# Mamba block and six-layer windowed-attention transformer with adaptive layer norm

A Trainium2 kernel in raw Bass, and a series of changes to it. Each change is traced through the code, then its result is given.

The kernel runs a Mamba block over two sequences and then six transformer layers with attention in windows of 32. The attention is a software pipeline of NSTEPS = 384 units. In step n, `project` works on unit n, `qk_transposed` on n-3, `scores` on n-5, `p_transposed` on n-6, `values` on n-7 and `out_transposed` on n-8, and the step functions are followed here in the order in which each engine's block lists them. The tensor engine writes the eight banks of `ps`, the scalar and vector engines read them into SBUF, and the GPSIMD engine rotates and scales queries and keys. Each result raises a semaphore once per unit (the shifted copies of V raise one of `v_sh` by 32), and within the pipeline reads and reuses of a bank or buffer are ordered by waits on those counts or, between the tensor engine's own matmuls and transposes, by its program order.

## The inputs

The reference program's inputs, by name, type and shape:

~~~text
L0_attn_resid: float32 [2, 1024, 128]
L0_attn_norm_w: float32 [128]
L0_attn_skip_w: float32 [256, 128]
L0_attn_in_w: float32 [256, 128]
L0_attn_conv_w: float32 [256, 1, 4]
L0_attn_conv_b: float32 [256]
L0_attn_Wd1: float32 [64, 256]
L0_attn_Wd2_w: float32 [256, 64]
L0_attn_Wd2_b: float32 [256]
L0_attn_WB: float32 [16, 256]
L0_attn_WC: float32 [16, 256]
L0_attn_A_log: float32 [256, 16]
L0_attn_W_D: float32 [256]
L0_attn_out_w: float32 [128, 256]
L0_ffn_Wqkv: float32 [6, 128, 3072]
L0_ffn_q_scale: float32 [6, 64]
L0_ffn_k_scale: float32 [6, 64]
L0_ffn_Wo: float32 [6, 1024, 128]
L0_ffn_ln_g: float32 [6, 128]
L0_ffn_ln_b: float32 [6, 128]
L0_ffn_W1: float32 [6, 128, 682]
L0_ffn_b1: float32 [6, 682]
L0_ffn_W2: float32 [6, 341, 128]
L0_ffn_b2: float32 [6, 128]
L0_c: float32 [2, 128]
L0_wmod: float32 [128, 768]
~~~

## The kernel

This version passes the check below. Parts that the changes do not touch are left out, as marked.

~~~python
from contextlib import ExitStack
import numpy as np
import concourse.bass as bass
from concourse import mybir
F32 = mybir.dt.float32
BF16 = mybir.dt.bfloat16
ALU = mybir.AluOpType
ACT = mybir.ActivationFunctionType
AX = mybir.AxisListType
P = 128
B, L, D = 2, 1024, 128
T = B * L
TILES = T // P
CH = 512
NCH = T // CH
E, N, DDELTA, DCONV = 256, 16, 64, 4
HALVES = E // P
EPS = 1e-5
DEPTH, HEADS, DH, WIN = 6, 16, 64, 32
INNER = HEADS * DH
PAIRS = HEADS // 2
STEP = 256
PHASE = PAIRS * L // STEP
NSTEPS = PHASE * B * 6
EXP_LN, GELU, SILU = 6, 10, 18
U_WO, U_MEAN, U_VAR, U_FFN, U_TAB = (6, 9), (7, 11), (8, 12), 15, 20
DI = int(D * 4 * 2 / 3)
MT = [(0, 128), (128, 128), (256, DI - 256)]
PAD = WIN
FAR = 1e30
LN_SCALE = 2.0 ** 16
NVEC = 9
def wait(eng, sem, value):
    if isinstance(value, int) and value <= 0:
        return
    eng.wait_ge(sem, value)
def load_set(nc, act, k):
    act.add_instruction(mybir.InstLoadActFuncSet(name=nc.get_next_instruction_name(), act_func_set_id=k))
def bcast_last(ap, n):
    return ap.unsqueeze(len(ap.shape)).to_broadcast(list(ap.shape) + [n])
def mamba_block(nc, d, keep):
    with ExitStack() as ctx:
        def sb(name, shape, dt=F32):
            return ctx.enter_context(nc.sbuf_tensor(name, shape, dt))
        def sem(name):
            return ctx.enter_context(nc.semaphore(name))
# ... lines 47 to 50 left out
        XN = sb("XN", [P, B, DCONV - 1 + L])
        scr = sb("scr", [P, 10, L])
        XC = sb("XC", [P, HALVES, T])
        DL = sb("DL", [P, HALVES, T])
        U = sb("U", [P, HALVES, T])
        SK = sb("SK", [P, HALVES, T])
        MID = sb("MID", [DDELTA + 2 * N, T])
# ... lines 58 to 70 left out
        BQ = [scr[:, 0, :], scr[:, 1, :], scr[:, 2, :], scr[:, 3, :]]
        DU = [scr[:, 4, :], scr[:, 5, :]]
        HS = [scr[:, 6, :], scr[:, 7, :]]
        HC = [scr[:, 8, :], scr[:, 9, :]]
        AEP = ps[:, 0:2, :].rearrange("p a b -> p (a b)")
        B_rows = nc.dram_tensor("B_rows", (N, T), F32).ap()
        x_in = SK[:].rearrange("p h t -> p (h t)")[:, 0:T].rearrange("p (n m) -> p n m", m=D)
        CEN = U[:, 0, :].rearrange("p (c m) -> p c m", m=CH)
        DEV = U[:, 1, :].rearrange("p (c m) -> p c m", m=CH)
        RST = DL[:, 0, :].rearrange("p (c m) -> p c m", m=CH)
        RMS = DL[:, 1, :].rearrange("p (c m) -> p c m", m=CH)
        SOFT = scr[:, 6:10, :].rearrange("p a (k m) -> p (a k) m", m=CH)
        MASK = scr[:, 4, 0:4 * P]
# ... lines 84 to 107 left out
        def chunk(t, c):
            return t[:, c * CH:(c + 1) * CH]
        def modcol(j, b):
            return MOD[:, j, b:b + 1]
        def xn_cols(c, tap=DCONV - 1):
            lo = (c % 2) * CH + tap
            return XN[:, c // 2, lo:lo + CH]
        block = ctx.enter_context(nc.Block())
        @block.sync
        def _(sp):
            for c in range(NCH):
                sp.dma_start(x_in[:, 4 * c:4 * c + 4, :], d["x"][:, 4 * c:4 * c + 4, :]).then_inc(ld_x[c], 16)
            sp.dma_start(cT[:], d["cT"]).then_inc(ld_mod, 16)
            sp.dma_start(w_mod[:], d["wmod"]).then_inc(ld_mod, 16)
            for dst, src in ((norm_w[:], d["norm_w"]), (w_in[:], d["in_wT"]), (w_tap[:], d["conv_rows"]),
                             (w_skip[:], d["skip_wT"])):
                sp.dma_start(dst, src).then_inc(ld_in, 16)
            for dst, src in ((cols[:], d["cols"]), (w_cat[:], d["w_cat"]), (w_d2[:], d["Wd2T"]),
                             (a_log[:], d["A_log"]), (w_out[:], d["out_wT"])):
                sp.dma_start(dst, src).then_inc(ld_w, 16)
            sp.dma_start(QKS[:], d["qks"]).then_inc(ld_qks, 16)
            sp.dma_start(MASK, d["mask"]).then_inc(ld_mask, 16)
            def fetch(b, n, k):
                src = B_rows[bass.ds(n, 1), b * L:(b + 1) * L].to_broadcast([P, L])
                sp.dma_start(BQ[k], src).then_inc(b_in[k], 16)
            def spill(b):
                sp.wait_ge(mid, 2 * b + 2)
                half = slice(b * L, (b + 1) * L)
                sp.dma_start(B_rows[:, half], MID[DDELTA:DDELTA + N, half]).then_inc(b_out[b], 16)
            spill(0)
            sp.wait_ge(b_out[0], 16)
            for n in range(4):
                fetch(0, n, n)
            spill(1)
            sp.wait_ge(b_out[1], 16)
            sp.dma_start(TC[0][:], d["tcos"]).then_inc(ld_tab, 16)
            sp.dma_start(TS[0][:], d["tsin"]).then_inc(ld_tab, 16)
            for t in range(3):
                sp.dma_start(W[:, :, t, :], d["Wqkv"][0, :, t * INNER:(t + 1) * INNER]
                             .rearrange("p (i m) -> p i m", i=PAIRS)).then_inc(ld_w0, 16)
            with sp.Fori(1, N // 4) as m:
                for k in range(4):
                    sp.wait_ge(du, (4 * m + (k - 3)) * HALVES)
                    fetch(0, 4 * m + k, k)
            with sp.Fori(0, N // 4) as m:
                for k in range(4):
                    sp.wait_ge(du, (4 * m + (N + k - 3)) * HALVES)
                    fetch(1, 4 * m + k, k)
            for k in range(4):
                sp.wait_ge(b_in[k], 16 * B * N // 4)
            for c in range(NCH):
                sp.wait_ge(ld_x[c], 16)
            sp.wait_ge(ld_mod, 32)
            sp.wait_ge(ld_in, 64)
            sp.wait_ge(ld_w, 80)
            sp.wait_ge(ld_qks, 16)
            sp.wait_ge(ld_mask, 16)
            sp.wait_ge(ld_tab, 32)
            sp.wait_ge(ld_w0, 48)
        @block.tensor
        def _(pe):
# ... lines 169 to 174 left out
            def mean(c):
                pe.wait_ge(s_xt, c + 1)
                wait(pe, cen, c - 1)
                nc.tensor.matmul(ps[:, 2 + c % 2, :], ones[:], chunk(XT, c), start=True, stop=True).then_inc(mean_ps, 1)
            def var(c):
                pe.wait_ge(sq, c + 1)
                wait(pe, lnv, c)
                nc.tensor.matmul(ps[:, 4, :], ones[:], DEV[:, c, :], start=True, stop=True).then_inc(var_ps, 1)
            def square(c):
                pe.wait_ge(r_sq, c + 1)
                wait(pe, r_ln, c)
                nc.tensor.matmul(ps[:, 5, :], ones[:], DEV[:, c, :], start=True, stop=True).then_inc(r_ps, 1)
            def conv(c, h, bank):
                pe.wait_ge(xn, c + 1)
# ... lines 189 to 192 left out
            def skips(c, h, bank):
                nc.tensor.matmul(ps[:, bank, :], w_skip[:, h * P:(h + 1) * P], xn_cols(c),
                                 start=True, stop=True).then_inc(skip_ps, 1)
            def cat(c, bank):
                pe.wait_ge(xc, 2 * c + 2)
# ... lines 198 to 201 left out
            def rate(c, h, bank):
                pe.wait_ge(mid, c + 1)
                nc.tensor.matmul(ps[:, bank, :], w_d2[:, h * P:(h + 1) * P], MID[0:DDELTA, c * CH:(c + 1) * CH],
                                 start=True, stop=True).then_inc(dl_ps, 1)
            pe.wait_ge(s_id, 1)
            turn(0)
# ... lines 208 to 307 left out
            def mean2(c):
                pe.wait_ge(x_new, c + 1)
                pe.wait_ge(y_d, B * HALVES)
                nc.tensor.matmul(ps[:, 4 + c, :], ones[:], chunk(XRES, c), start=True, stop=True).then_inc(m2_ps, 1)
            def var2(c):
                pe.wait_ge(sq2, c + 1)
                nc.tensor.matmul(ps[:, c, :], ones[:], DEV[:, c, :], start=True, stop=True).then_inc(v2_ps, 1)
            pe.wait_ge(scan, B * N * HALVES)
            out(0)
# ... lines 317 to 328 left out
        def _(act):
            def turned(c):
                act.wait_ge(s_xtp, c + 1)
                nc.scalar.copy(chunk(XT, c), ps[:, c % 2, :]).then_inc(s_xt, 1)
            def deviation(c):
                act.wait_ge(cen, c + 1)
                nc.scalar.activation(DEV[:, c, :], CEN[:, c, :], ACT.Square).then_inc(sq, 1)
            def inverse(c):
                act.wait_ge(var_ps, c + 1)
                nc.scalar.activation(RST[:, c, :], ps[:, 4, :], ACT.Ln, bias=epsc[:]).then_inc(lnv, 1)
                act.wait_ge(lnv, c + 1)
                nc.scalar.activation(RST[:, c, :], RST[:, c, :], ACT.Exp, scale=-0.5).then_inc(rstd, 1)
            def power(c):
                act.wait_ge(hh, c + 1)
                nc.scalar.activation(DEV[:, c, :], chunk(H1, c), ACT.Square).then_inc(r_sq, 1)
            def level(c):
                act.wait_ge(r_ps, c + 1)
                nc.scalar.activation(RMS[:, c, :], ps[:, 5, :], ACT.Ln, bias=epsc[:]).then_inc(r_ln, 1)
                act.wait_ge(r_ln, c + 1)
                nc.scalar.activation(RMS[:, c, :], RMS[:, c, :], ACT.Exp, scale=-0.5).then_inc(r_rstd, 1)
            def silu(c, h, bank):
                act.wait_ge(conv_ps, 2 * c + h + 1)
                nc.scalar.activation(chunk(XC[:, h, :], c), ps[:, bank, :], ACT.Silu,
                                     bias=cols[:, h, 0:1]).then_inc(xc, 1)
            def gate_in(c, h, bank):
                act.wait_ge(skip_ps, 2 * c + h + 1)
                nc.scalar.activation(chunk(SK[:, h, :], c), ps[:, bank, :], ACT.Silu).then_inc(skip, 1)
            def middle(c, bank):
                act.wait_ge(cat_ps, c + 1)
                nc.scalar.copy(chunk(MID, c), ps[0:DDELTA + 2 * N, bank, :]).then_inc(mid, 1)
            def soft(c, banks):
                for h in range(HALVES):
                    n = 2 * c + h
                    act.wait_ge(dl_ps, n + 1)
                    nc.scalar.activation(SOFT[:, n, :], ps[:, banks[h], :], ACT.Abs,
                                         bias=cols[:, h, 1:2]).then_inc(sp_abs, 1)
                act.wait_ge(sp_abs, 2 * c + 2)
                both = SOFT[:, 2 * c:2 * c + 2, :]
# ... lines 367 to 417 left out
            def decay(b, n, h):
                t = (b * N + n) * HALVES + h
                wait(act, scan, t)
                nc.scalar.activation(AEP, DL[:, h, b * L:(b + 1) * L], ACT.Exp,
                                     scale=a_neg[:, h, bass.ds(n, 1)]).then_inc(ae, 1)
# ... lines 423 to 430 left out
            def deviation2(c):
                act.wait_ge(cen2, c + 1)
                nc.scalar.activation(DEV[:, c, :], CEN[:, c, :], ACT.Square).then_inc(sq2, 1)
            def inverse2(c):
                act.wait_ge(v2_ps, c + 1)
                nc.scalar.activation(RST[:, c, :], ps[:, c, :], ACT.Ln, bias=epsc[:]).then_inc(lnv2, 1)
                act.wait_ge(lnv2, c + 1)
                nc.scalar.activation(RST[:, c, :], RST[:, c, :], ACT.Exp, scale=-0.5).then_inc(rstd2, 1)
            def upper(c):
                act.wait_ge(z2, c + 1)
                nc.scalar.activation(XS[0:D // 2, c // 2, PAD + (c % 2) * CH:PAD + (c % 2 + 1) * CH],
                                     CEN[0:D // 2, c, :], ACT.Identity, bias=MOD[0:D // 2, 3, c // 2:c // 2 + 1],
                                     scale=MOD[0:D // 2, 4, c // 2:c // 2 + 1]).then_inc(xs_ready, 1)
# ... lines 444 to 456 left out
        def _(dve):
            def centre(c):
                dve.wait_ge(mean_ps, c + 1)
                nc.vector.tensor_tensor(CEN[:, c, :], chunk(XT, c), ps[:, 2 + c % 2, :], ALU.subtract).then_inc(cen, 1)
            def scaled(c):
                dve.wait_ge(rstd, c + 1)
                dve.wait_ge(sq, c + 1)
                nc.vector.tensor_tensor(CEN[:, c, :], CEN[:, c, :], RST[:, c, :], ALU.mult).then_inc(z, 1)
            def normed(c):
                dve.wait_ge(r_rstd, c + 1)
                dve.wait_ge(hh, c + 1)
                nc.vector.tensor_tensor(xn_cols(c), chunk(H1, c), RMS[:, c, :], ALU.mult).then_inc(xn, 1)
            centre(0)
            dve.wait_ge(s_mod, 1)
# ... lines 471 to 482 left out
            for i, j in enumerate((2, 5)):
                nc.vector.tensor_scalar(gtmp[:, i, 0, :], MOD[:, j, :], 0.0, 2.0, ALU.is_ge, ALU.mult).then_inc(s_modf, 1)
                nc.vector.scalar_tensor_tensor(gtmp[:, i, 1, :], MOD[:, j, :], -1.0, MOD[:, j, :],
                                               ALU.mult, ALU.max).then_inc(s_modf, 1)
            dve.wait_ge(s_modf, 6)
            nc.vector.tensor_scalar(gtmp[:, :, 1, :], gtmp[:, :, 1, :], 0.25, None, ALU.max).then_inc(s_modf, 1)
            dve.wait_ge(s_modf, 7)
            for i, j in enumerate((2, 5)):
                nc.vector.scalar_tensor_tensor(MOD[:, j, :], gtmp[:, i, 0, :], -1.0, gtmp[:, i, 1, :],
                                               ALU.add, ALU.mult).then_inc(s_modf, 1)
            dve.wait_ge(s_aexp, 1)
            nc.vector.tensor_scalar(a_neg[:], a_neg[:], -1.0, None, ALU.mult).then_inc(s_aneg, 1)
            def relu(c, banks):
                for h in range(HALVES):
# ... lines 497 to 516 left out
            def do_scan(b, n, h):
# ... lines 518 to 520 left out
                wait(dve, hc, t - 1)
                nc.vector.tensor_tensor_scan(HS[h], AEP, DU[h], 0.0, ALU.mult, ALU.add).then_inc(scan, 1)
            def do_hc(b, n, h):
                t = (b * N + n) * HALVES + h
# ... lines 525 to 527 left out
                nc.vector.tensor_tensor(HC[h], HS[h], ps[:, 2:4, :].rearrange("p a b -> p (a b)"),
                                        ALU.mult).then_inc(hc, 1)
            for b in range(B):
                def one(n, b=b):
# ... lines 532 to 542 left out
                for h in range(HALVES):
                    dve.wait_ge(yacc, (b + 1) * N * HALVES - 1 + h)
                    v = XC[:, h, b * L:(b + 1) * L]
                    nc.vector.scalar_tensor_tensor(v, v, cols[:, h, 2:3],
                                                   ps[:, 4 + 2 * h:6 + 2 * h, :].rearrange("p a b -> p (a b)"),
                                                   ALU.mult, ALU.add).then_inc(y_d, 1)
            def residual(c):
                dve.wait_ge(o_ps, c + 1)
                nc.vector.tensor_tensor(chunk(H1, c), chunk(H1, c), ps[:, c, :], ALU.add).then_inc(o_h, 1)
                dve.wait_ge(o_h, c + 1)
                nc.vector.scalar_tensor_tensor(chunk(XRES, c), chunk(H1, c), modcol(2, c // 2), chunk(XT, c),
                                               ALU.mult, ALU.add).then_inc(x_new, 1)
            def centre2(c):
                dve.wait_ge(m2_ps, c + 1)
# ... lines 557 to 560 left out
            def scaled2(c):
                dve.wait_ge(rstd2, c + 1)
                dve.wait_ge(sq2, c + 1)
                nc.vector.tensor_tensor(CEN[:, c, :], CEN[:, c, :], RST[:, c, :], ALU.mult).then_inc(z2, 1)
            dve.wait_ge(s_modf, 9)
            residual(0)
# ... lines 567 to 578 left out
        def _(pool):
            nc.gpsimd.memset(ident[:], 0.0).then_inc(s_id0, 1)
            pool.wait_ge(s_id0, 1)
            nc.gpsimd.affine_select(out=ident[:], in_=ident[:], compare_op=ALU.not_equal, fill=1.0, base=0,
# ... lines 583 to 585 left out
            nc.gpsimd.memset(XN[:, :, 0:DCONV - 1], 0.0).then_inc(s_pads, 1)
            nc.gpsimd.memset(XS[:, :, 0:PAD + 1], 0.0).then_inc(s_pads, 1)
            pool.wait_ge(ld_in, 64)
            nc.gpsimd.tensor_scalar(w_in[:], w_in[:], norm_w[:, 0:1], None, ALU.mult).then_inc(s_fold, 1)
            nc.gpsimd.tensor_scalar(w_skip[:], w_skip[:], norm_w[:, 0:1], None, ALU.mult).then_inc(s_taps, 1)
            pool.wait_ge(s_fold, 1)
            pool.wait_ge(s_pads, 2)
            nc.gpsimd.tensor_tensor(w_tap[:], w_tap[:], w_in[:].unsqueeze(1).to_broadcast([P, DCONV, E]),
                                    ALU.mult).then_inc(s_taps, 1)
            pool.wait_ge(s_modf, 2)
            for c in range(NCH):
                pool.wait_ge(z, c + 1)
                nc.gpsimd.tensor_scalar(chunk(H1, c), CEN[:, c, :], modcol(1, c // 2), modcol(0, c // 2),
                                        ALU.mult, ALU.add).then_inc(hh, 1)
            pool.wait_ge(ld_mask, 16)
            pool.wait_ge(s_id, 1)
# ... lines 602 to 606 left out
            def drives(c, h):
# ... lines 608 to 611 left out
                nc.gpsimd.tensor_tensor(u, DL[:, h, c * CH:(c + 1) * CH], XC[:, h, c * CH:(c + 1) * CH],
                                        ALU.mult).then_inc(u_done, 1)
            def scale_table(k):
                if k == 0:
                    pool.wait_ge(q4, 2)
                    pool.wait_ge(ld_tab, 32)
                piece = (TC, TS)[k % 2][0][:, k // 2, :]
                nc.gpsimd.tensor_tensor(piece, piece, QK4[:].rearrange("p x h d -> p (x h d)"), ALU.mult).then_inc(tabs, 1)
            def drive(b, m, k, h):
                n = 4 * m + k
                t = (b * N + n) * HALVES + h
                pool.wait_ge(b_in[k], 16 * (b * (N // 4) + m + 1))
                wait(pool, scan, t - 1)
                nc.gpsimd.tensor_tensor(DU[h], U[:, h, b * L:(b + 1) * L], BQ[k], ALU.mult).then_inc(du, 1)
            def gate(c, h):
                if h == 0:
                    pool.wait_ge(y_d, (c // 2 + 1) * HALVES)
                v = chunk(XC[:, h, :], c)
                nc.gpsimd.tensor_tensor(v, v, chunk(SK[:, h, :], c), ALU.mult).then_inc(y_g, 1)
            for c in range(2):
                for h in range(HALVES):
# ... lines 633 to 659 left out
            for c in range(NCH):
                pool.wait_ge(z2, c + 1)
                lo = PAD + 1 + (c % 2) * CH
                nc.gpsimd.tensor_scalar(XS[D // 2:D, c // 2, lo:lo + CH], CEN[D // 2:D, c, :],
                                        MOD[D // 2:D, 4, c // 2:c // 2 + 1], MOD[D // 2:D, 3, c // 2:c // 2 + 1],
                                        ALU.mult, ALU.add).then_inc(xs_ready, 1)
def transformer_block(nc, d, keep):
    with ExitStack() as ctx:
        def sb(name, shape, dt=F32):
            return ctx.enter_context(nc.sbuf_tensor(name, shape, dt))
        def sem(name):
            return ctx.enter_context(nc.semaphore(name))
# ... lines 672 to 674 left out
        WO = sb("WO", [P, PAIRS, D])
        W1 = sb("W1", [P, 2 * DI])
        W2 = sb("W2", [P, 3, D])
        VEC = sb("VEC", [P, NVEC, DEPTH])
        TC = keep["TC"] + [sb("TC1", [P, L // P, 2 * P])]
        TS = keep["TS"] + [sb("TS1", [P, L // P, 2 * P])]
        lnb = sb("lnb", [P, 1])
        LEAST = sb("LEAST", [P, 8])
        QKT = sb("QKT", [P, 2, PAD + L])
        V = sb("V", [P, 16, 4, DH + 1])
        OT = sb("OT", [P, 2, PAIRS, CH])
        CEN = sb("CEN", [P, 2, CH])
        DEV = sb("DEV", [P, 2, CH])
        HID = sb("HID", [P, 2, 3, CH])
        SQ = sb("SQ", [P, 2, 8, DH])
        PC = sb("PC", [P, 2, 8, DH])
        PS = sb("PS", [P, 2, 8, DH])
        QK = sb("QK", [P, 2, 8, DH])
        SS = sb("SS", [P, 2, 8])
        RN = sb("RN", [P, 2, 8])
        MN = sb("MN", [P, 2, 4])
        PR = sb("PR", [P, 2, 2, P])
        PT = sb("PT", [P, 2, 2, P])
        RC = sb("RC", [P, 2, 4])
        ON = sb("ON", [P, 2, 4, DH])
        OUT = OT[:].rearrange("p c k m -> p (c k m)")[:, 0:T].rearrange("p (n m) -> p n m", m=D)
# ... lines 701 to 719 left out
        def place(m):
            return m // PHASE % B, m // (2 * PHASE), m % PHASE // 4, m % 4, m % 2
        def x_cols(b, c):
            return XS[:, b, PAD + c * CH:PAD + (c + 1) * CH]
        def x_halves(b, c):
            lo = PAD + c * CH
            return (slice(0, D // 2), XS[0:D // 2, b, lo:lo + CH]), (slice(D // 2, D), XS[D // 2:D, b, lo + 1:lo + 1 + CH])
        def vec(k, l, size=P):
            return VEC[0:size, k, l:l + 1]
        block = ctx.enter_context(nc.Block())
        @block.sync
        def _(sp):
            def load_pair(l, i):
                sp.dma_start(W[:, i, :, :], qkv_dram[l, :, i]).then_inc(w_pair[i], 16)
            def load_tables(l):
                sp.dma_start(TC[l % 2][:], d["tcos"]).then_inc(w_tab[l % 2], 16)
                sp.dma_start(TS[l % 2][:], d["tsin"]).then_inc(w_tab[l % 2], 16)
            def load_w1(l):
                sp.dma_start(W1[:], d["W1"][l]).then_inc(w_1, 16)
            def load_w2(l):
                sp.dma_start(W2[:, 0:2, :], d["W2"][l, 0:256, :].rearrange("(k p) m -> p k m", p=P)).then_inc(w_2, 16)
                sp.dma_start(W2[0:DI - 256, 2, :], d["W2"][l, 256:DI, :]).then_inc(w_2, 16)
# ... lines 742 to 753 left out
            for n in range(NSTEPS + PHASE):
                u, t = n % PHASE, n // PHASE - 1
                if n < NSTEPS:
                    b, l, i, s, par = place(n)
                    sp.wait_ge(v_cp, n + 1)
                    if n >= 4:
                        sp.wait_ge(v_sh[n % 4], 32 * (n // 4))
                    k0 = 2 * (n % 8)
                    k1 = k0 + 1 if s == 0 else k0
                    sp.dma_start(V[WIN:P, k0:k0 + 2, 2:4, :], V[0:P - WIN, k0:k0 + 2, 0:2, :]).then_inc(v_sh[n % 4], 16)
                    sp.dma_start(V[0:WIN, k1:k0 + 2, 2:4, :], V[P - WIN:P, k1 - 1:k0 + 1, 0:2, :]).then_inc(v_sh[n % 4], 16)
                    if b == 1 and s == 3 and l + 1 < DEPTH:
                        sp.wait_ge(v_ps, n + 1)
# ... lines 767 to 785 left out
            for c in range(NCH):
                sp.wait_ge(fcp, c + 1)
                sp.dma_start(d["out"][:, 4 * c:4 * c + 4, :], OUT[:, 4 * c:4 * c + 4, :]).then_inc(stored[c], 16)
            for c in range(NCH):
                sp.wait_ge(stored[c], 16)
            for i in range(PAIRS):
                sp.wait_ge(w_pair[i], 16 * (DEPTH - 1))
            for i in range(2):
                sp.wait_ge(w_tab[i], 32 * (DEPTH // 2 - 1 + i))
            for k in range(4):
                sp.wait_ge(v_sh[k], 8 * NSTEPS)
            sp.wait_ge(ld_vec, 16 * 7)
            sp.wait_ge(w_o, 16 * DEPTH)
            sp.wait_ge(w_1, 16 * DEPTH)
            sp.wait_ge(w_2, 32 * DEPTH)
        def slot_quad(j):
            return (j % 4) // 2, (j // 4) * 2 + j % 2
        @block.tensor
        def _(pe):
            def out_transposed(n):
                m = n - 8
                if not 0 <= m < NSTEPS:
                    return
                wait(pe, pr, min(n - 5, NSTEPS))
                wait(pe, oT, m)
                pe.wait_ge(on, m + 1)
                for k in range(2):
                    src = ON[:, m % 2, :, :].rearrange("p (k h) d -> p k (h d)", k=2)[:, k, :]
                    mm = nc.tensor.transpose(ps[:, 4, (1 + k) * P:(2 + k) * P], src, ident[:])
                mm.then_inc(oT_ps, 1)
            def scores(n):
                m = n - 5
                if not 0 <= m < NSTEPS:
                    return
                b, l, i, s, par = place(m)
                if m == 0:
                    pe.wait_ge(s_ones, 2)
                wait(pe, pr, m)
                wait(pe, oT, m - 3)
                for h in range(2):
                    nc.tensor.matmul(ps[:, 4 + h, 0:P], identb[:], MASKB[:, int(s == 0), h, :], start=True, stop=True)
                pe.wait_ge(qkT, m + 1)
                for h in range(2):
                    for j in range(8):
                        slot, quad = slot_quad(j)
                        c0 = PAD + s * STEP + j * WIN
                        mm = nc.tensor.matmul(ps[32 * quad:32 * quad + 32, 4 + h, slot * DH:(slot + 1) * DH],
                                              QKT[DH * h:DH * h + DH, 0, c0:c0 + WIN],
                                              QKT[DH * h:DH * h + DH, 1, c0 - WIN:c0 + WIN],
                                              start=False, stop=True, skip_group_check=True)
                mm.then_inc(s_ps, 1)
            def values(n):
                m = n - 7
                if not 0 <= m < NSTEPS:
                    return
                pe.wait_ge(pT, m + 1)
                pe.wait_ge(v_sh[m % 4], 32 * (m // 4 + 1))
                wait(pe, on, m)
                for h in range(2):
                    for j in (0, 2, 1, 3, 4, 6, 5, 7):
                        slot, quad = slot_quad(j)
                        r = slice(64 * slot, 64 * slot + 64)
                        q = j % 4
                        g = (j // 4) * 2 + h
                        mm = nc.tensor.matmul(ps[32 * q:32 * q + 32, 6, g * (DH + 1):(g + 1) * (DH + 1)],
                                              PT[r, m % 2, h, 32 * quad:32 * quad + 32],
                                              V[r, 2 * (m % 8) + j // 4, 2 * (1 - j % 2) + h, :], start=True, stop=True)
                mm.then_inc(o_ps, 1)
            def qk_transposed(n):
                m = n - 3
                if not 0 <= m < NSTEPS:
                    return
                pe.wait_ge(qk, m + 1)
                wait(pe, qkT, m)
                for x in range(2):
                    for k in range(2):
                        src = QK[:, m % 2, :, :].rearrange("p (k x h) d -> p k x (h d)", k=2, x=2)[:, k, x, :]
                        mm = nc.tensor.transpose(ps[:, 2, (x * 2 + k) * P:(x * 2 + k + 1) * P], src, ident[:])
                mm.then_inc(qkT_ps, 1)
            def project(n):
                if n >= NSTEPS:
                    return
                b, l, i, s, par = place(n)
                if s == 0 and b == 0:
                    wait(pe, w_pair[i], 16 * l)
                if s % 2 == 0 and i == 0 and l > 0:
                    pe.wait_ge(x2, 2 * (n // PHASE - 2) + s // 2 + 1)
                wait(pe, prods, n - 1)
                cols = [XS[:, b, PAD + s * STEP + k * P:PAD + s * STEP + (k + 1) * P] for k in range(2)]
                for k in range(2):
                    mm = nc.tensor.matmul(ps[:, par, k * 2 * P:(k + 1) * 2 * P], cols[k],
                                          W[:, i, 0:2, :].rearrange("p t m -> p (t m)"), start=True, stop=True)
                mm.then_inc(qk_ps, 1)
                wait(pe, v_cp, n)
                wait(pe, pT, n - 6)
                for k in range(2):
                    mm = nc.tensor.matmul(ps[:, 3, k * P:(k + 1) * P], cols[k], W[:, i, 2, :], start=True, stop=True)
                mm.then_inc(v_ps, 1)
            def p_transposed(n):
                m = n - 6
                if not 0 <= m < NSTEPS:
                    return
                pe.wait_ge(pr, m + 1)
                wait(pe, pT, m)
                wait(pe, v_cp, min(n, NSTEPS))
                for h in range(2):
                    mm = nc.tensor.transpose(ps[:, 3, (2 + h) * P:(3 + h) * P], PR[:, m % 2, h, :], ident[:])
                mm.then_inc(pT_ps, 1)
            def out_proj(t, c):
                l, k0 = t // 2, 2 * t + c
                if t % 2 == 0 and c == 0:
                    pe.wait_ge(w_o, 16 * (l + 1))
                pe.wait_ge(oT, PHASE * (t + 1) - 2 + 2 * c)
                if c == 0:
                    wait(pe, x2, 2 * t - 1)
                if c == 1:
                    pe.wait_ge(lnv, k0)
                for k in range(PAIRS):
                    mm = nc.tensor.matmul(ps[:, 7, :], WO[:, k, :], OT[:, c, k, :], start=(k == 0), stop=(k == PAIRS - 1))
                mm.then_inc(wo_ps, 1)
            def mean(t, c):
                k0 = 2 * t + c
                pe.wait_ge(x1, k0 + 1)
                nc.tensor.matmul(ps[:, 7, :], ones[:], x_cols(t % 2, c), start=True, stop=True).then_inc(mean_ps, 1)
            def var(t, c):
                k0 = 2 * t + c
                pe.wait_ge(fsq, k0 + 1)
                pe.wait_ge(cen, k0 + 1)
                nc.tensor.matmul(ps[:, 7, :], ones[:], DEV[:, c, :], start=True, stop=True).then_inc(var_ps, 1)
            def feed_forward(t, n):
                l = t // 2
# ... lines 917 to 919 left out
                pe.wait_ge(lnv, 2 * t + 2)
                pe.wait_ge(prods, min(n, NSTEPS))
                for k in range(6):
                    c, m = k // 3, k % 3
# ... lines 924 to 927 left out
                    nc.tensor.matmul(ps[0:size, banks[k % 2], :], W1[:, DI + m0:DI + m0 + size], CEN[:, c, :],
                                     start=True, stop=True).then_inc(gate_ps, 1)
                for k in range(6):
                    c, m = k // 3, k % 3
# ... lines 932 to 936 left out
                    nc.tensor.matmul(ps[0:size, banks[k % 2], :], W1[:, m0:m0 + size], CEN[:, c, :],
                                     start=True, stop=True).then_inc(up_ps, 1)
                if t % 2 == 0:
                    pe.wait_ge(w_2, 32 * (l + 1))
# ... lines 941 to 973 left out
        def _(act):
# ... lines 975 to 983 left out
            def exponents(n):
# ... lines 985 to 987 left out
                act.wait_ge(mn, m + 1)
                wait(act, pT_ps, m - 1)
                for h in range(2):
                    for slot in range(2):
                        e = nc.scalar.activation(PR[:, m % 2, h, slot * DH:(slot + 1) * DH],
                                                 ps[:, 4 + h, slot * DH:(slot + 1) * DH], ACT.Exp, scale=-1.0,
                                                 bias=MN[:, m % 2, 2 * h + slot:2 * h + slot + 1])
                e.then_inc(pr, 1)
            def copy_out(n):
                m = n - 8
                if not 0 <= m < NSTEPS:
                    return
                b, l, i, s, par = place(m)
                act.wait_ge(oT_ps, m + 1)
                act.wait_ge(s_ps, min(n - 4, NSTEPS))
                act.wait_ge(mn, min(n - 4, NSTEPS))
                if i == 0 and m >= PHASE:
                    act.wait_ge(wo_ps, 2 * (m // PHASE - 1) + s // 2 + 1)
                nc.scalar.copy(OT[:, s // 2, i, (s % 2) * STEP:(s % 2 + 1) * STEP], ps[:, 4, P:3 * P]).then_inc(oT, 1)
            def copy_qk(n):
                m = n - 3
                if not 0 <= m < NSTEPS:
                    return
                b, l, i, s, par = place(m)
                act.wait_ge(qkT_ps, m + 1)
                wait(act, s_ps, m - 2)
                c0 = PAD + s * STEP
                nc.scalar.copy(QKT[:, :, c0:c0 + STEP], ps[:, 2, :].rearrange("p (x c) -> p x c", x=2)).then_inc(qkT, 1)
            def squares(n):
                if n >= NSTEPS:
                    return
                act.wait_ge(qk_ps, n + 1)
                wait(act, ss, n - 1)
                nc.scalar.activation(SQ[:, n % 2, :, :].rearrange("p a d -> p (a d)"), ps[:, n % 2, :],
                                     ACT.Square).then_inc(sq, 1)
            def copy_p(n):
                m = n - 6
                if not 0 <= m < NSTEPS:
                    return
                act.wait_ge(pT_ps, m + 1)
                wait(act, o_ps, m - 1)
                nc.scalar.copy(PT[:, m % 2, :, :].rearrange("p h q -> p (h q)"), ps[:, 3, 2 * P:4 * P]).then_inc(pT, 1)
            def copy_v(n):
                if n >= NSTEPS:
                    return
                act.wait_ge(v_ps, n + 1)
                if n < 6:
                    act.wait_ge(s_ones, 2)
                wait(act, pT_ps, n - 5)
                wait(act, o_ps, n - 7)
                k0 = 2 * (n % 8)
                nc.scalar.copy(V[:, k0:k0 + 2, 0:2, 0:DH],
                               ps[:, 3, 0:2 * P].rearrange("p (k a d) -> p k a d", k=2, d=DH)).then_inc(v_cp, 1)
            def logs(n):
                m = n - 1
                if not 0 <= m < NSTEPS:
                    return
                act.wait_ge(ssm, m + 1)
                nc.scalar.activation(SS[:, m % 2, :], SS[:, m % 2, :], ACT.Ln, scale=LN_SCALE).then_inc(lns, 1)
            def deviation(t, c):
                act.wait_ge(cen, 2 * t + c + 1)
                nc.scalar.activation(DEV[:, c, :], CEN[:, c, :], ACT.Square).then_inc(fsq, 1)
            def inverse(t, c):
                k0 = 2 * t + c
                act.wait_ge(var_ps, k0 + 1)
                nc.scalar.activation(DEV[:, c, :], ps[:, 7, :], ACT.Ln, bias=epsc[:]).then_inc(lnv, 1)
                act.wait_ge(lnv, k0 + 1)
                nc.scalar.activation(DEV[:, c, :], DEV[:, c, :], ACT.Exp, scale=-0.5).then_inc(rstd, 1)
# ... lines 1056 to 1089 left out
            for c in range(NCH):
                act.wait_ge(fT_ps, c + 1)
                nc.scalar.copy(OUT[:, 4 * c:4 * c + 4, :].rearrange("p k m -> p (k m)"), ps[:, 2 + c, :]).then_inc(fcp, 1)
        @block.vector
        def _(dve):
            dve.wait_ge(s_least, 1)
            def least(n):
                m = n - 5
                if not 0 <= m < NSTEPS:
                    return
                dve.wait_ge(s_ps, m + 1)
                wait(dve, pr, m - 1)
                nc.vector.tensor_reduce(MN[:, m % 2, :].rearrange("p (h a) -> p h a", h=2),
                                        ps[:, 4:6, 0:P].rearrange("p h (a d) -> p h a d", d=DH),
                                        AX.X, ALU.min).then_inc(mn, 1)
            def normalise(n):
                m = n - 7
                if not 0 <= m < NSTEPS:
                    return
                dve.wait_ge(o_ps, m + 1)
                o = ps[:, 6, 0:4 * (DH + 1)].rearrange("p (a d) -> p a d", d=DH + 1)
                wait(dve, on, m - 1)
                nc.vector.reciprocal(RC[:, m % 2, :].unsqueeze(2), o[:, :, DH:DH + 1]).then_inc(rc, 1)
                dve.wait_ge(rc, m + 1)
                wait(dve, oT_ps, m - 1)
                nc.vector.tensor_tensor(ON[:, m % 2, :, :], o[:, :, 0:DH], bcast_last(RC[:, m % 2, :], DH),
                                        ALU.mult).then_inc(on, 1)
            def norms(n):
                m = n - 1
                if not 0 <= m < NSTEPS:
                    return
                dve.wait_ge(sq, m + 1)
                wait(dve, rn, m - 1)
                nc.vector.tensor_reduce(SS[:, m % 2, :], SQ[:, m % 2, :, :], AX.X, ALU.add).then_inc(ss, 1)
                dve.wait_ge(ss, m + 1)
                nc.vector.tensor_tensor(SS[:, m % 2, :], SS[:, m % 2, :], LEAST[:], ALU.max).then_inc(ssm, 1)
            def tables(n):
                m = n - 1
                if not 0 <= m < NSTEPS:
                    return
                b, l, i, s, par = place(m)
                if i == 0 and b == 0:
# ... lines 1132 to 1137 left out
                nc.vector.tensor_tensor(PS[:, par, :, :].rearrange("p (k a) d -> p k (a d)", k=2), src,
                                        TS[l % 2][:, 2 * s:2 * s + 2, :], ALU.mult).then_inc(prods, 1)
            def add_attn(t, c):
                dve.wait_ge(wo_ps, 2 * t + c + 1)
# ... lines 1142 to 1149 left out
            def hidden(t, n):
                banks = (7, (n + 1) % 2)
                for k in range(6):
# ... lines 1153 to 1156 left out
                    nc.vector.scalar_tensor_tensor(HID[0:size, c, m, :], ps[0:size, banks[k % 2], :], vec(3 + m, t // 2, size),
                                                   HID[0:size, c, m, :], ALU.add, ALU.mult).then_inc(hid, 1)
            def add_ffn(t, n):
                banks = (7, (n + 1) % 2)
# ... lines 1161 to 1191 left out
        def _(pool):
            nc.gpsimd.memset(VEC[:], 0.0).then_inc(s_vz, 1)
            nc.gpsimd.memset(V[:, :, :, DH:DH + 1], 1.0).then_inc(s_ones, 1)
            nc.gpsimd.memset(QKT[:, :, 0:PAD], 0.0).then_inc(s_ones, 1)
            pool.wait_ge(s_ones, 2)
            nc.gpsimd.memset(V[0:WIN, 0:16:8, 2:4, :], 0.0).then_inc(s_v0, 1)
            nc.gpsimd.memset(lnb[:], float(np.log(LN_SCALE) / 2)).then_inc(s_lnb, 1)
            nc.gpsimd.memset(LEAST[:], 1e-24).then_inc(s_least, 1)
            def scale_rows(l):
                wait(pool, tabs, 8 * (l - 1))
                for h in range(2):
                    nc.gpsimd.tensor_copy(QK4[:, :, h, :], QKS[:, l, :, :]).then_inc(q4, 1)
            def scale_tables(l, j):
                pool.wait_ge(q4, 2 * l)
                pool.wait_ge(w_tab[l % 2], 32 * ((l + 1) // 2))
                for tab in (TC, TS):
                    piece = tab[l % 2][:, 2 * j:2 * j + 2, :]
                    nc.gpsimd.tensor_tensor(piece, piece, QK4[:].rearrange("p x h d -> p (x h d)").unsqueeze(1)
                                            .to_broadcast([P, 2, 2 * P]), ALU.mult).then_inc(tabs, 1)
            def rotate(n):
                m = n - 1
                if not 0 <= m < NSTEPS:
                    return
                pool.wait_ge(prods, m + 1)
                wait(pool, qkT_ps, m - 1)
                par, hd = m % 2, DH // 2
                nc.gpsimd.tensor_tensor(QK[:, par, :, 0:hd], PC[:, par, :, 0:hd], PS[:, par, :, hd:DH], ALU.add)
                nc.gpsimd.tensor_tensor(QK[:, par, :, hd:DH], PC[:, par, :, hd:DH], PS[:, par, :, 0:hd],
                                        ALU.add).then_inc(rot, 1)
                pool.wait_ge(rot, m + 1)
                pool.wait_ge(rn, m + 1)
                nc.gpsimd.tensor_tensor(QK[:, par, :, :], QK[:, par, :, :], bcast_last(RN[:, par, :], DH),
                                        ALU.mult).then_inc(qk, 1)
            def affine(t, c):
                k0 = 2 * t + c
                if t == 0 and c == 0:
                    pool.wait_ge(ld_vec, 16 * 7)
                pool.wait_ge(rstd, k0 + 1)
                pool.wait_ge(cen, k0 + 1)
                pool.wait_ge(fsq, k0 + 1)
                nc.gpsimd.tensor_tensor(CEN[:, c, :], CEN[:, c, :], DEV[:, c, :], ALU.mult).then_inc(z, 1)
                pool.wait_ge(z, k0 + 1)
                nc.gpsimd.tensor_scalar(CEN[:, c, :], CEN[:, c, :], vec(0, t // 2), vec(1, t // 2),
                                        ALU.mult, ALU.add).then_inc(xg, 1)
            for n in range(NSTEPS + PHASE):
                u, t = n % PHASE, n // PHASE - 1
                b, l, i, s, par = place(n)
                rotate(n)
                if b == 1 and l + 1 < DEPTH and U_TAB <= u < U_TAB + 4:
                    if u == U_TAB:
                        scale_rows(l + 1)
                    scale_tables(l + 1, u - U_TAB)
                if t >= 0:
                    for c in range(2):
                        if u == U_VAR[c]:
                            affine(t, c)
def adaln_kernel(nc, d):
    with ExitStack() as ctx:
        def sb(name, shape, dt=F32):
            return ctx.enter_context(nc.sbuf_tensor(name, shape, dt))
        keep = {
# ... lines 1253 to 1266 left out
            "ps": ctx.enter_context(nc.psum_tensor("ps", [P, 8, CH], F32)),
# ... lines 1268 to 1295 left out
def kernel(**inputs):
# ... lines 1297 to 1301 left out
    def give(name, a):
        a = np.ascontiguousarray(a)
        arrays["in_" + name] = a
        return nc.dram_tensor("in_" + name, a.shape, _mybir.dt.from_np(a.dtype), kind="ExternalInput").ap()
# ... lines 1306 to 1309 left out
    def halves(v):
        return v.reshape(HALVES, P, -1).transpose(1, 0, 2)
# ... lines 1312 to 1335 left out
    d["out"] = nc.dram_tensor("out", (TILES, P, D), F32, kind="ExternalOutput").ap().rearrange("n p m -> p n m")
# ... lines 1337 to 1340 left out
~~~

## The check

Each version is built for the chip and then run in the instruction-level simulator with its race detector on. The run must end, and the outputs must be finite and agree with the reference within bounds. A version can fail by a data race (a PSUM bank conflict among them), a semaphore race, a deadlock, NaN or inf, wrong values, a read of memory that it has not written, or a refusal by the build. The simulator fills memory that was never written with NaN and refuses most reads of bytes that still belong to an earlier tile.

## Change 1, to the kernel above

~~~diff
--- before.py
+++ after.py
@@ -806,8 +806,9 @@
                 m = n - 8
                 if not 0 <= m < NSTEPS:
                     return
-                wait(pe, pr, min(n - 5, NSTEPS))
-                wait(pe, oT, m)
+                if n >= NSTEPS:
+                    wait(pe, pr, min(n - 5, NSTEPS))
+                    wait(pe, oT, m)
                 pe.wait_ge(on, m + 1)
                 for k in range(2):
                     src = ON[:, m % 2, :, :].rearrange("p (k h) d -> p k (h d)", k=2)[:, k, :]
@@ -820,11 +821,15 @@
                 b, l, i, s, par = place(m)
                 if m == 0:
                     pe.wait_ge(s_ones, 2)
-                wait(pe, pr, m)
-                wait(pe, oT, m - 3)
+                if n >= NSTEPS:
+                    wait(pe, pr, m)
+                    wait(pe, oT, m - 3)
                 for h in range(2):
+                    if h == 0:
+                        wait(pe, qkT, min(n - 3, NSTEPS))
+                    if h == 1 and n >= 7:
+                        pe.wait_ge(v_sh[(n - 7) % 4], 32 * ((n - 7) // 4 + 1))
                     nc.tensor.matmul(ps[:, 4 + h, 0:P], identb[:], MASKB[:, int(s == 0), h, :], start=True, stop=True)
-                pe.wait_ge(qkT, m + 1)
                 for h in range(2):
                     for j in range(8):
                         slot, quad = slot_quad(j)
@@ -839,8 +844,9 @@
                 if not 0 <= m < NSTEPS:
                     return
                 pe.wait_ge(pT, m + 1)
-                pe.wait_ge(v_sh[m % 4], 32 * (m // 4 + 1))
-                wait(pe, on, m)
+                if n >= NSTEPS + 5:
+                    pe.wait_ge(v_sh[m % 4], 32 * (m // 4 + 1))
+                    wait(pe, on, m)
                 for h in range(2):
                     for j in (0, 2, 1, 3, 4, 6, 5, 7):
                         slot, quad = slot_quad(j)
@@ -856,7 +862,8 @@
                 if not 0 <= m < NSTEPS:
                     return
                 pe.wait_ge(qk, m + 1)
-                wait(pe, qkT, m)
+                if n < 5:
+                    wait(pe, qkT, m)
                 for x in range(2):
                     for k in range(2):
                         src = QK[:, m % 2, :, :].rearrange("p (k x h) d -> p k x (h d)", k=2, x=2)[:, k, x, :]
@@ -877,18 +884,23 @@
                                           W[:, i, 0:2, :].rearrange("p t m -> p (t m)"), start=True, stop=True)
                 mm.then_inc(qk_ps, 1)
                 wait(pe, v_cp, n)
-                wait(pe, pT, n - 6)
                 for k in range(2):
+                    if k == 1:
+                        wait(pe, pr, n - 4)
                     mm = nc.tensor.matmul(ps[:, 3, k * P:(k + 1) * P], cols[k], W[:, i, 2, :], start=True, stop=True)
                 mm.then_inc(v_ps, 1)
             def p_transposed(n):
                 m = n - 6
                 if not 0 <= m < NSTEPS:
                     return
-                pe.wait_ge(pr, m + 1)
-                wait(pe, pT, m)
-                wait(pe, v_cp, min(n, NSTEPS))
+                if n >= NSTEPS:
+                    pe.wait_ge(pr, m + 1)
+                    wait(pe, v_cp, NSTEPS)
+                if n < 8:
+                    wait(pe, pT, m)
                 for h in range(2):
+                    if h == 1 and n < NSTEPS:
+                        wait(pe, oT, n - 7)
                     mm = nc.tensor.transpose(ps[:, 3, (2 + h) * P:(3 + h) * P], PR[:, m % 2, h, :], ident[:])
                 mm.then_inc(pT_ps, 1)
             def out_proj(t, c):
~~~

The change drops or narrows several waits in the tensor engine's attention functions and adds `pr`, `oT`, `qkT` and `v_sh` waits between matmuls and transposes. Two things are to be checked: whether `pr` at `n - 4` inside `project` and `oT` at `n - 7` inside `p_transposed` are reachable without later tensor work, and whether each dropped wait remains implied by an earlier one.

`pr` reaches n-4 through unit n-5: `scores(n)`, listed ahead of `project(n)`, raises `s_ps`, `least` raises `mn`, and `exponents` follows. Its wait for `pT_ps` at n-6 is met by `p_transposed(n-1)`. `oT` reaches n-7 through `copy_out` of unit n-8, which needs `out_transposed(n)`, `scores(n)` and `least`; its `wo_ps` wait falls at u = 8 to 11, behind `U_WO`'s 6 and 9. Both scalar functions are listed ahead of `copy_p` and `copy_v`, so neither count needs later tensor work.

The Trainium skill's TensorE page has matmuls start and complete in program order, so one wait covers later calls. What `out_transposed(n)` and `scores(n)` lose, `pr` at n-5 and `oT` at n-8, was awaited by `project(n-1)` and `p_transposed(n-1)`. `values(n)` has `v_sh` from `scores(n)` and `on` at n-7 from `out_transposed(n)`. `qk_transposed(n)` has `qkT` at n-3 from `scores(n)`, where `copy_qk(n-1)` meets it. `project(n)` and `p_transposed(n)` have `pT` at n-6 from `values(n)`; the latter has `pr` and `v_cp` from `project(n)`. Once `project` or `scores` has ended, the explicit waits apply.

Verdict: it passes the check.

Result: the version passed the check.

## Change 2, to the kernel above

~~~diff
--- before.py
+++ after.py
@@ -798,8 +798,9 @@
             sp.wait_ge(w_o, 16 * DEPTH)
             sp.wait_ge(w_1, 16 * DEPTH)
             sp.wait_ge(w_2, 32 * DEPTH)
-        def slot_quad(j):
-            return (j % 4) // 2, (j // 4) * 2 + j % 2
+        def window(slot, quad):
+            return quad // 2 * 4 + slot * 2 + quad % 2
+        spread_tiles = [(0, 0), (1, 2), (0, 1), (1, 3), (0, 2), (1, 0), (0, 3), (1, 1)]
         @block.tensor
         def _(pe):
             def out_transposed(n):
@@ -825,10 +826,9 @@
                 for h in range(2):
                     nc.tensor.matmul(ps[:, 4 + h, 0:P], identb[:], MASKB[:, int(s == 0), h, :], start=True, stop=True)
                 pe.wait_ge(qkT, m + 1)
-                for h in range(2):
-                    for j in range(8):
-                        slot, quad = slot_quad(j)
-                        c0 = PAD + s * STEP + j * WIN
+                for slot in range(2):
+                    for h, quad in spread_tiles:
+                        c0 = PAD + s * STEP + window(slot, quad) * WIN
                         mm = nc.tensor.matmul(ps[32 * quad:32 * quad + 32, 4 + h, slot * DH:(slot + 1) * DH],
                                               QKT[DH * h:DH * h + DH, 0, c0:c0 + WIN],
                                               QKT[DH * h:DH * h + DH, 1, c0 - WIN:c0 + WIN],
@@ -842,12 +842,11 @@
                 pe.wait_ge(v_sh[m % 4], 32 * (m // 4 + 1))
                 wait(pe, on, m)
                 for h in range(2):
-                    for j in (0, 2, 1, 3, 4, 6, 5, 7):
-                        slot, quad = slot_quad(j)
+                    for slot, quad in spread_tiles:
+                        j = window(slot, quad)
                         r = slice(64 * slot, 64 * slot + 64)
-                        q = j % 4
-                        g = (j // 4) * 2 + h
-                        mm = nc.tensor.matmul(ps[32 * q:32 * q + 32, 6, g * (DH + 1):(g + 1) * (DH + 1)],
+                        g = slot * 2 + h
+                        mm = nc.tensor.matmul(ps[32 * quad:32 * quad + 32, 6, g * (DH + 1):(g + 1) * (DH + 1)],
                                               PT[r, m % 2, h, 32 * quad:32 * quad + 32],
                                               V[r, 2 * (m % 8) + j // 4, 2 * (1 - j % 2) + h, :], start=True, stop=True)
                 mm.then_inc(o_ps, 1)
@@ -1003,7 +1002,8 @@
                 act.wait_ge(mn, min(n - 4, NSTEPS))
                 if i == 0 and m >= PHASE:
                     act.wait_ge(wo_ps, 2 * (m // PHASE - 1) + s // 2 + 1)
-                nc.scalar.copy(OT[:, s // 2, i, (s % 2) * STEP:(s % 2 + 1) * STEP], ps[:, 4, P:3 * P]).then_inc(oT, 1)
+                nc.scalar.copy(OT[:, s // 2, i, (s % 2) * STEP:(s % 2 + 1) * STEP].rearrange("p (w k c) -> p k w c", w=2, k=2),
+                               ps[:, 4, P:3 * P].rearrange("p (k w c) -> p k w c", k=2, w=2)).then_inc(oT, 1)
             def copy_qk(n):
                 m = n - 3
                 if not 0 <= m < NSTEPS:
~~~

The change reorders the matmuls of `scores` and `values` through `spread_tiles`, places `values` outputs by `quad`, and permutes columns in `copy_out`. Two things are to be checked: whether matmuls in `values` from different 64-row slots never write one quadrant of bank 6 at the same time, and whether the rearranged `copy_out` returns every window to its own columns of `OT`.

`values` takes `PT` and `V` from the 64 rows that start at `64 * slot` and now writes bank 6 at partitions `32 * quad`. `spread_tiles` starts (0, 0), (1, 2), (0, 1), (1, 3), (0, 2). For h = 0 the second matmul reads rows 64 to 127 and writes partitions 64 to 95 from column 130. The fifth reads rows 0 to 63 and writes the same partitions from column 0. Each is 65 columns wide, and the loop holds no wait.

The Trainium skill's PSUM page says that two TensorE writes from different row tiles of one tiling mode into one bank and quadrant collide, with an error from four fp32 columns up. The removed `q = j % 4` kept slot 0 on quadrants 0 and 1 and slot 1 on 2 and 3; that separation is gone.

In `copy_out`, a window arrives at column 128·slot + 64·(quad // 2) + 32·(quad % 2). The views swap `k` and `w`, giving 128·(quad // 2) + 64·slot + 32·(quad % 2), which is 32·j. The columns are right, but the two row tiles race in bank 6.

Verdict: it fails with a data race.

Result: the version failed with a data race.

~~~text
PsumBankConflict: PSUM bank conflict (core 0): PE WRITE(ps) and the earlier PE WRITE(ps) both use PSUM bank 6, partitions 64-95, and nothing orders them: the earlier instruction is PE instruction #400 and engine PE is only synchronized with PE instructions through #380. PSUM collision: two Tensor Engine matmuls from different row tiles (stationary operands at SBUF partitions 64 and 0, tiling mode 64x32) write the same PSUM bank quadrant (partitions 64-95 and 64-95) without ordering. The PE array runs different row tiles of one tiling mode concurrently; on trn2 this is NRT error 1004 (PSUM_COLLISION) at 4 or more fp32 columns per matmul and silently wrong sums at 1-2 columns. Order the two with a semaphore wait, or put them on different banks. (neuron-cc's scheduler fences such pairs, in a pass concourse does not run; Tile serializes the accesses to each PSUM bank.)
[cut]
~~~

## Change 3, to the kernel above

This one passes the check and is taken as given; later changes start from it.

~~~diff
--- before.py
+++ after.py
@@ -798,8 +798,9 @@
             sp.wait_ge(w_o, 16 * DEPTH)
             sp.wait_ge(w_1, 16 * DEPTH)
             sp.wait_ge(w_2, 32 * DEPTH)
-        def slot_quad(j):
-            return (j % 4) // 2, (j // 4) * 2 + j % 2
+        def window(slot, quad):
+            return quad // 2 * 4 + slot * 2 + quad % 2
+        spread_tiles = [(0, 0), (1, 2), (0, 1), (1, 3), (0, 2), (1, 0), (0, 3), (1, 1)]
         @block.tensor
         def _(pe):
             def out_transposed(n):
@@ -825,10 +826,9 @@
                 for h in range(2):
                     nc.tensor.matmul(ps[:, 4 + h, 0:P], identb[:], MASKB[:, int(s == 0), h, :], start=True, stop=True)
                 pe.wait_ge(qkT, m + 1)
-                for h in range(2):
-                    for j in range(8):
-                        slot, quad = slot_quad(j)
-                        c0 = PAD + s * STEP + j * WIN
+                for slot in range(2):
+                    for h, quad in spread_tiles:
+                        c0 = PAD + s * STEP + window(slot, quad) * WIN
                         mm = nc.tensor.matmul(ps[32 * quad:32 * quad + 32, 4 + h, slot * DH:(slot + 1) * DH],
                                               QKT[DH * h:DH * h + DH, 0, c0:c0 + WIN],
                                               QKT[DH * h:DH * h + DH, 1, c0 - WIN:c0 + WIN],
@@ -841,13 +841,12 @@
                 pe.wait_ge(pT, m + 1)
                 pe.wait_ge(v_sh[m % 4], 32 * (m // 4 + 1))
                 wait(pe, on, m)
+                wait(pe, v_cp, min(n, NSTEPS))
                 for h in range(2):
-                    for j in (0, 2, 1, 3, 4, 6, 5, 7):
-                        slot, quad = slot_quad(j)
+                    for slot, quad in spread_tiles:
+                        j = window(slot, quad)
                         r = slice(64 * slot, 64 * slot + 64)
-                        q = j % 4
-                        g = (j // 4) * 2 + h
-                        mm = nc.tensor.matmul(ps[32 * q:32 * q + 32, 6, g * (DH + 1):(g + 1) * (DH + 1)],
+                        mm = nc.tensor.matmul(ps[32 * quad:32 * quad + 32, 3 + 3 * slot, h * (DH + 1):(h + 1) * (DH + 1)],
                                               PT[r, m % 2, h, 32 * quad:32 * quad + 32],
                                               V[r, 2 * (m % 8) + j // 4, 2 * (1 - j % 2) + h, :], start=True, stop=True)
                 mm.then_inc(o_ps, 1)
@@ -877,9 +876,9 @@
                                           W[:, i, 0:2, :].rearrange("p t m -> p (t m)"), start=True, stop=True)
                 mm.then_inc(qk_ps, 1)
                 wait(pe, v_cp, n)
-                wait(pe, pT, n - 6)
+                wait(pe, on, n - 6)
                 for k in range(2):
-                    mm = nc.tensor.matmul(ps[:, 3, k * P:(k + 1) * P], cols[k], W[:, i, 2, :], start=True, stop=True)
+                    mm = nc.tensor.matmul(ps[:, 3, (2 + k) * P:(3 + k) * P], cols[k], W[:, i, 2, :], start=True, stop=True)
                 mm.then_inc(v_ps, 1)
             def p_transposed(n):
                 m = n - 6
@@ -887,9 +886,9 @@
                     return
                 pe.wait_ge(pr, m + 1)
                 wait(pe, pT, m)
-                wait(pe, v_cp, min(n, NSTEPS))
+                wait(pe, on, m)
                 for h in range(2):
-                    mm = nc.tensor.transpose(ps[:, 3, (2 + h) * P:(3 + h) * P], PR[:, m % 2, h, :], ident[:])
+                    mm = nc.tensor.transpose(ps[:, 6, (2 + h) * P:(3 + h) * P], PR[:, m % 2, h, :], ident[:])
                 mm.then_inc(pT_ps, 1)
             def out_proj(t, c):
                 l, k0 = t // 2, 2 * t + c
@@ -1003,7 +1002,8 @@
                 act.wait_ge(mn, min(n - 4, NSTEPS))
                 if i == 0 and m >= PHASE:
                     act.wait_ge(wo_ps, 2 * (m // PHASE - 1) + s // 2 + 1)
-                nc.scalar.copy(OT[:, s // 2, i, (s % 2) * STEP:(s % 2 + 1) * STEP], ps[:, 4, P:3 * P]).then_inc(oT, 1)
+                nc.scalar.copy(OT[:, s // 2, i, (s % 2) * STEP:(s % 2 + 1) * STEP].rearrange("p (w k c) -> p k w c", w=2, k=2),
+                               ps[:, 4, P:3 * P].rearrange("p (k w c) -> p k w c", k=2, w=2)).then_inc(oT, 1)
             def copy_qk(n):
                 m = n - 3
                 if not 0 <= m < NSTEPS:
@@ -1026,7 +1026,7 @@
                     return
                 act.wait_ge(pT_ps, m + 1)
                 wait(act, o_ps, m - 1)
-                nc.scalar.copy(PT[:, m % 2, :, :].rearrange("p h q -> p (h q)"), ps[:, 3, 2 * P:4 * P]).then_inc(pT, 1)
+                nc.scalar.copy(PT[:, m % 2, :, :].rearrange("p h q -> p (h q)"), ps[:, 6, 2 * P:4 * P]).then_inc(pT, 1)
             def copy_v(n):
                 if n >= NSTEPS:
                     return
@@ -1037,7 +1037,7 @@
                 wait(act, o_ps, n - 7)
                 k0 = 2 * (n % 8)
                 nc.scalar.copy(V[:, k0:k0 + 2, 0:2, 0:DH],
-                               ps[:, 3, 0:2 * P].rearrange("p (k a d) -> p k a d", k=2, d=DH)).then_inc(v_cp, 1)
+                               ps[:, 3, 2 * P:4 * P].rearrange("p (k a d) -> p k a d", k=2, d=DH)).then_inc(v_cp, 1)
             def logs(n):
                 m = n - 1
                 if not 0 <= m < NSTEPS:
@@ -1107,13 +1107,14 @@
                 if not 0 <= m < NSTEPS:
                     return
                 dve.wait_ge(o_ps, m + 1)
-                o = ps[:, 6, 0:4 * (DH + 1)].rearrange("p (a d) -> p a d", d=DH + 1)
+                o = ps[:, 3:7:3, 0:2 * (DH + 1)].rearrange("p s (h d) -> p s h d", h=2)
+                inv = RC[:, m % 2, :].rearrange("p (s h) -> p s h", s=2)
                 wait(dve, on, m - 1)
-                nc.vector.reciprocal(RC[:, m % 2, :].unsqueeze(2), o[:, :, DH:DH + 1]).then_inc(rc, 1)
+                nc.vector.reciprocal(inv.unsqueeze(3), o[:, :, :, DH:DH + 1]).then_inc(rc, 1)
                 dve.wait_ge(rc, m + 1)
                 wait(dve, oT_ps, m - 1)
-                nc.vector.tensor_tensor(ON[:, m % 2, :, :], o[:, :, 0:DH], bcast_last(RC[:, m % 2, :], DH),
-                                        ALU.mult).then_inc(on, 1)
+                nc.vector.tensor_tensor(ON[:, m % 2, :, :].rearrange("p (s h) d -> p s h d", s=2), o[:, :, :, 0:DH],
+                                        bcast_last(inv, DH), ALU.mult).then_inc(on, 1)
             def norms(n):
                 m = n - 1
                 if not 0 <= m < NSTEPS:
~~~

## Change 4, on top of change 3

~~~diff
--- before.py
+++ after.py
@@ -807,8 +807,9 @@
                 m = n - 8
                 if not 0 <= m < NSTEPS:
                     return
-                wait(pe, pr, min(n - 5, NSTEPS))
-                wait(pe, oT, m)
+                if n >= NSTEPS:
+                    wait(pe, pr, min(n - 5, NSTEPS))
+                    wait(pe, oT, m)
                 pe.wait_ge(on, m + 1)
                 for k in range(2):
                     src = ON[:, m % 2, :, :].rearrange("p (k h) d -> p k (h d)", k=2)[:, k, :]
@@ -1033,7 +1034,6 @@
                 act.wait_ge(v_ps, n + 1)
                 if n < 6:
                     act.wait_ge(s_ones, 2)
-                wait(act, pT_ps, n - 5)
                 wait(act, o_ps, n - 7)
                 k0 = 2 * (n % 8)
                 nc.scalar.copy(V[:, k0:k0 + 2, 0:2, 0:DH],
~~~

The change keeps the `pr` and `oT` waits of `out_transposed` only from `NSTEPS` on and removes the `pT_ps` wait from `copy_v`. Two things are to be checked: whether earlier tensor-engine waits order `out_transposed` after the previous step's `exponents` and `copy_out` reads of bank 4, and whether `copy_v` can read bank 3 without any order against `p_transposed`.

`out_transposed` writes `ps[:, 4, ...]`, columns 128 to 383, and `exponents` reads columns 0 to 127 of bank 4 for h = 0. At n = 8 the version it starts from awaited `pr` at 3, the end of unit 2, whose scores step 7 wrote. Now only `on` at 1 is awaited. In step 7, `scores` awaited `pr` at 2 and `p_transposed` awaited m + 1 = 2. The other scalar counts of that step were `pT` at 1, `v_cp` at 7 and `qkT` at 4, all from step 6 or earlier. `on` at 1 comes from `normalise` of unit 0, and `least` of unit 2 ahead of it awaited `pr` only at 1.

Nothing therefore holds the transpose behind the `exponents` of unit 2. Vector and scalar columns aside, one bank is one RAM per partition, so the disjoint columns do not help: write and read collide in bank 4. The lost `oT` wait opens the same gap against `copy_out`, but only from n = 9, because at n = 8 it was 0.

`copy_v` reads bank 3 and `p_transposed` writes bank 6, so that removal is harmless.

Verdict: it fails with a data race.

Result: the version failed with a data race.

~~~text
PsumBankConflict: PSUM bank conflict (core 0): PE WRITE(ps) and the earlier Activation READ(ps) both use PSUM bank 4, partitions 0-31, and nothing orders them: the earlier instruction is Activation instruction #187 and engine PE is only synchronized with Activation instructions through #183. Two engines may not access one 2048-byte PSUM bank within the same 32-partition quadrant at the same time, reads included and whether or not their bytes overlap (here partitions 0-127 on Activation and 0-127 on PE): the bank is one single-ported RAM per partition and the hardware does not arbitrate. On trn2 the NEFF runs to completion and NRT reports TRAINIUM_NC_ERROR_TYPE_PSUM_COLLISION (NRT_EXEC_COMPLETED_WITH_ERR, code 1004), a colliding read can return corrupted data and a colliding Activation or DVE write is mostly dropped; measured for every pairing of a PE write, an Activation read or write and a DVE read or write in one block, clean across quadrants and across banks. Order the two with a semaphore wait, or put them on different banks. (neuron-cc's scheduler fences such pairs, in a pass concourse does not run; Tile serializes the accesses to each PSUM bank.)
[cut]
~~~
